# A change to a kernel

A Trainium2 kernel in Tile. Each change is traced through the code before it is run; then its result is given, and at the end why.

## The inputs

From the reference program:

~~~python
kernel_name = 'mk_adaln_ffn_d1_seqx_r2_9d275b'
~~~

The reference program's inputs, by name, type and shape:

~~~text
x: float32 [16, 512, 512]
fside_16xSxS_0: float32 [16, 512, 512]
cond_64: float32 [16, 64]
mask_BxS_bk0: bool [16, 512]
L0_cond_g_in: float32 [512]
L0_cond_null_attn_bias: float32 [16]
L0_cond_Wq: float32 [512, 1024]
L0_cond_Wkv: float32 [512, 128]
L0_cond_Wo: float32 [1024, 512]
L0_cond_g_out: float32 [512]
L0_ffn_norm_weight: float32 [512]
L0_ffn_router_weight: float32 [16, 512]
L0_ffn_router_bias: float32 [16]
L0_ffn_fc1_weight: float32 [16, 2048, 512]
L0_ffn_fc1_bias: float32 [16, 2048]
L0_ffn_fc2_weight: float32 [16, 512, 2048]
L0_ffn_fc2_bias: float32 [16, 512]
~~~

## The kernel

This version passes the check below.

~~~python
from contextlib import ExitStack
import concourse.bass as bass
import concourse.tile as tile
from concourse import mybir
from concourse.masks import make_identity
from concourse._compat import with_exitstack
F32 = mybir.dt.float32
BF16 = mybir.dt.bfloat16
F16 = mybir.dt.float16
I32 = mybir.dt.int32
U8 = mybir.dt.uint8
AF = mybir.ActivationFunctionType
ALU = mybir.AluOpType
AX = mybir.AxisListType
PSUM = bass.MemoryType.PSUM
DRAM = bass.MemoryType.DRAM
P = 128
EPS = 1e-5
BIG = float(2.0**100)
@with_exitstack
def tile_adaln_ffn(
    ctx: ExitStack,
    tc: tile.TileContext,
    x: bass.AP,
    bias: bass.AP,
    null_kv: bass.AP,
    mask: bass.AP,
    g_in: bass.AP,
    null_bias: bass.AP,
    wq: bass.AP,
    wkv: bass.AP,
    wo: bass.AP,
    g_out: bass.AP,
    norm_w: bass.AP,
    router_w: bass.AP,
    router_b: bass.AP,
    fc1: bass.AP,
    fc1_b: bass.AP,
    fc2: bass.AP,
    fc2_b: bass.AP,
    out: bass.AP,
):
    nc = tc.nc
    B, N, D = x.shape
    H = 2 * bias.shape[0]
    DH = null_kv.shape[1]
    E, _, F = fc1.shape
    NT = B * N
    TT = NT // P
    CAP = NT // E
    DC = D // P
    FC = F // P
    QB = N // P
    HP = H // 2
    NC = P // E
    CR = TT // NC
    G = CAP // P
    scale = DH ** -0.5
    assert 2 * DH == P and DC == QB == G == 4 and N == D == CAP == 512
    ext = [P * (q + 1) for q in range(QB)]
    off = [sum(ext[:q]) for q in range(QB)]
    SW = off[-1] + ext[-1]
    PB = 3 * (QB - 1) + QB
    toff = [sum(QB - k for k in range(kb)) for kb in range(QB)]
    TB = SW // P
    SQ = 32
    SN = P // SQ
    x_t = x.rearrange("b n d -> (b n) d")
    out_t = out.rearrange("b n d -> (b n) d")
    dram = ctx.enter_context(tc.tile_pool(name="dram", bufs=1, space=DRAM))
    table = dram.tile([NT, D], F32, name="table")
    gtab = dram.tile([NT, E], F32, name="gtab")
    ctab = dram.tile([E * TT, P], F32, name="ctab")
    keep = ctx.enter_context(tc.tile_pool(name="keep", bufs=1))
    ident = keep.tile([P, P], F32, name="ident")
    make_identity(nc, ident)
    lt = keep.tile([P, E, TT], F32, name="lt")
    ones = keep.tile([P, P], F32, name="ones")
    nc.vector.memset(ones, 1.0)
    same = keep.tile([P, P], F32, name="same")
    same_v = same.rearrange("p (e c) -> p e c", c=NC)
    nc.gpsimd.affine_select(
        out=same_v, in_=ones.rearrange("p (e c) -> p e c", c=NC), pattern=[[-NC, E], [0, NC]],
        compare_op=ALU.is_ge, fill=0.0, base=0, channel_multiplier=1,
    )
    nc.gpsimd.affine_select(
        out=same_v, in_=same_v, pattern=[[NC, E], [0, NC]],
        compare_op=ALU.is_ge, fill=0.0, base=NC - 1, channel_multiplier=-1,
    )
    ahead_of = keep.tile([P, P], F32, name="ahead_of")
    nc.gpsimd.affine_select(
        out=ahead_of, in_=same, pattern=[[1, P]], compare_op=ALU.is_ge, fill=0.0,
        base=-1, channel_multiplier=-1,
    )
    same16 = keep.tile([P, P], F16, name="same16")
    nc.vector.tensor_copy(same16, same)
    ahead16 = keep.tile([P, P], F16, name="ahead16")
    nc.vector.tensor_copy(ahead16, ahead_of)
    bits = keep.tile([P, 31], I32, name="bits")
    for k in range(31):
        nc.vector.memset(bits[:, k : k + 1], 1 << k)
    class Pinned:
        def __init__(self, engine):
            self.engine = engine
        def __getattr__(self, name):
            made = getattr(self.engine, name)
            return lambda *args, **kwargs: tc.keep_in_program_order(made(*args, **kwargs))
    te, ve, se = Pinned(nc.tensor), Pinned(nc.vector), Pinned(nc.scalar)
    with ExitStack() as st:
        const = st.enter_context(tc.tile_pool(name="const", bufs=1))
        work = st.enter_context(tc.tile_pool(name="work", bufs=2))
        xnp = st.enter_context(tc.tile_pool(name="xnp", bufs=QB))
        small = st.enter_context(tc.tile_pool(name="small", bufs=4))
        seq = st.enter_context(tc.tile_pool(name="seq", bufs=2))
        biasp = st.enter_context(tc.tile_pool(name="biasp", bufs=2))
        probs = st.enter_context(tc.tile_pool(name="probs", bufs=2))
        probd = st.enter_context(tc.tile_pool(name="probd", bufs=1))
        probt = st.enter_context(tc.tile_pool(name="probt", bufs=1))
        qap = st.enter_context(tc.tile_pool(name="qap", bufs=2))
        outp = st.enter_context(tc.tile_pool(name="outp", bufs=2 * HP))
        ps_s = st.enter_context(tc.tile_pool(name="ps_s", bufs=4, space=PSUM))
        ps_t = st.enter_context(tc.tile_pool(name="ps_t", bufs=1, space=PSUM))
        ps_m = st.enter_context(tc.tile_pool(name="ps_m", bufs=3, space=PSUM))
        wkv_c = wkv.rearrange("(c p) n -> p c n", p=P)
        wvk_sb = const.tile([P, DC, 2 * DH], F32, name="wvk_sb")
        g_in_sb = const.tile([P, DC], F32, name="g_in_sb")
        wq_sb = const.tile([P, DC, H * DH], F32, name="wq_sb")
        nb_sb = const.tile([P, H], F32, name="nb_sb")
        nn_sb = const.tile([P, H], F32, name="nn_sb")
        vk_col = const.tile([P, 1], F32, name="vk_col")
        nv_col = const.tile([P, 1], F32, name="nv_col")
        wo_sb = const.tile([P, HP, D], F32, name="wo_sb")
        g_out_sb = const.tile([P, D], F32, name="g_out_sb")
        nw_sb = const.tile([P, D], F32, name="nw_sb")
        rw_sb = const.tile([P, DC, E], F32, name="rw_sb")
        rb_sb = const.tile([P, E], F32, name="rb_sb")
        nc.scalar.dma_start(out=g_in_sb, in_=g_in)
        for j in range(2):
            nc.scalar.dma_start(
                out=wvk_sb[:, :, j * DH : (j + 1) * DH], in_=wkv_c[:, :, (1 - j) * DH : (2 - j) * DH]
            )
            nc.scalar.dma_start(
                out=vk_col[j * DH : (j + 1) * DH, :],
                in_=null_kv[1 - j].rearrange("(d o) -> d o", o=1),
            )
        for c in range(DC):
            nc.scalar.dma_start(out=wq_sb[:, c, :], in_=wq[c * P : (c + 1) * P, :])
        nc.scalar.dma_start(out=nb_sb, in_=null_bias.partition_broadcast(P))
        for j in range(2):
            nc.scalar.dma_start(
                out=nv_col[j * DH : (j + 1) * DH, :], in_=null_kv[1].rearrange("(d o) -> d o", o=1)
            )
        nc.scalar.dma_start(out=wo_sb, in_=wo.rearrange("(c p) n -> p c n", p=P))
        nc.scalar.dma_start(out=g_out_sb, in_=g_out.partition_broadcast(P))
        nc.scalar.dma_start(out=nw_sb, in_=norm_w.partition_broadcast(P))
        nc.scalar.dma_start(out=rw_sb, in_=router_w.rearrange("(c p) e -> p c e", p=P))
        nc.scalar.dma_start(out=rb_sb, in_=router_b.partition_broadcast(P))
        mhalf = const.tile([P, 1], F32, name="mhalf")
        nc.vector.memset(mhalf, -0.5)
        one_sb = const.tile([P, P], BF16, name="one_sb")
        nc.vector.memset(one_sb, 0.0)
        for j in range(2):
            nc.vector.memset(one_sb[j * DH : j * DH + 1, :], 1.0)
        kms = []
        for i in range(2):
            km = const.tile([P, N], BF16, name=f"km{i}")
            nc.vector.memset(km, 0.0)
            kms.append(km)
        class Norm:
            def __init__(self, tag):
                self.tag = tag
            def column(self, name, n=1):
                return small.tile([P, n], F32, name=f"{self.tag}_{name}", tag=f"{self.tag}_{name}")
            def inv_sqrt(self, src, mul):
                t = self.column("t")
                ve.tensor_scalar(t, src, mul, EPS, ALU.mult, ALU.add)
                r = self.column("r")
                nc.gpsimd.tensor_tensor(r, t, mhalf, ALU.pow)
                return r
            def measure(self, src):
                self.src = src
                s6 = self.column("s6", nc.vector.BN_STATS_DIM)
                ve.bn_stats(s6, src)
                self.mv = self.column("mv", nc.vector.BN_AGGR_DIM)
                ve.bn_aggr(self.mv, s6)
                self.r = self.inv_sqrt(self.mv[:, 1:2], 1.0)
            def apply(self, dst):
                ve.tensor_scalar(dst, self.src, self.mv[:, 0:1], self.r, ALU.subtract, ALU.mult)
        def load_bias(p):
            bt = biasp.tile([P, 2, SW], F32, name=f"bias_{p}", tag="bias")
            nc.sync.dma_start(out=bt, in_=bias[p % HP])
            for q in range(QB):
                diag = bt[:, :, off[q] + ext[q] - P : off[q] + ext[q]]
                nc.gpsimd.affine_select(
                    out=diag, in_=diag, pattern=[[0, 2], [-1, P]],
                    compare_op=ALU.is_ge, fill=-BIG, base=0, channel_multiplier=1,
                )
            return bt
        class Sequence:
            def __init__(self, b):
                self.b = b
                self.xts, self.xns, self.ots, self.xfs, self.zs, self.zps = {}, {}, [], {}, {}, {}
            def load(self, t):
                b = self.b
                rows = slice(b * N + t * P, b * N + (t + 1) * P)
                xt = work.tile([P, D], F32, name=f"x_{b}_{t}", tag="x")
                nc.sync.dma_start(out=xt, in_=x_t[rows, :])
                nc.sync.dma_start(out=out_t[rows, :], in_=xt)
                self.xts[t] = xt
            def turn(self, t):
                if t == 0:
                    self.xnt = seq.tile([P, DC, N], F32, name=f"xnt_{self.b}", tag="xnt")
                tp = ps_t.tile([P, DC, P], F32, name=f"xtp_{self.b}_{t}", tag="t")
                for c in range(DC):
                    te.transpose(tp[:, c, :], self.xns[t][:, c * P : (c + 1) * P], ident)
                ve.tensor_tensor(
                    self.xnt[:, :, t * P : (t + 1) * P], tp,
                    g_in_sb.unsqueeze(2).to_broadcast([P, DC, P]), ALU.mult,
                )
            def mask(self):
                m8 = small.tile([DH + 1, N], U8, name=f"m8_{self.b}", tag="m8", bufs=1)
                self.km = kms[self.b % 2]
                for r in (0, DH):
                    nc.sync.dma_start(out=m8[r : r + 1, :], in_=mask[self.b : self.b + 1, :])
                for r in (0, DH):
                    ve.tensor_scalar(
                        self.km[r : r + 1, :], m8[r : r + 1, :], BIG, -BIG, ALU.mult, ALU.add
                    )
            def keys_values(self, i):
                if i == 0:
                    self.ka = seq.tile([P, N], F32, name=f"ka_{self.b}", tag="ka")
                    self.vt = seq.tile([DH, N], F32, name=f"vt_{self.b}", tag="vt")
                toks = slice(i * N // 2, (i + 1) * N // 2)
                kp = ps_m.tile([P, N // 2], F32, name=f"kp_{self.b}_{i}", tag="m")
                for c in range(DC):
                    te.matmul(
                        kp, wvk_sb[:, c, :], self.xnt[:, c, toks], start=(c == 0), stop=(c == DC - 1)
                    )
                se.activation(self.ka[DH:, toks], kp[DH:, :], AF.Identity, bias=vk_col[DH:, :])
                ve.tensor_scalar(self.vt[:, toks], kp[:DH, :], vk_col[:DH, :], None, ALU.add)
                nc.sync.dma_start(out=self.ka[:DH, toks], in_=self.ka[DH:, toks])
            def turn_values(self):
                tp = ps_t.tile([P, QB, DH], F32, name=f"vtp_{self.b}", tag="t")
                for t in range(QB):
                    te.transpose(tp[:, t, :], self.vt[:, t * P : (t + 1) * P], ident[:DH, :DH])
                self.vp = seq.tile([P, QB, DH], F32, name=f"vp_{self.b}", tag="vp")
                se.copy(self.vp, tp)
            def project(self, t, i):
                b = self.b
                if i == 0:
                    self.zs[t] = work.tile([P, D], F32, name=f"z_{b}_{t}", tag="z")
                cols = slice(i * D // 2, (i + 1) * D // 2)
                op = ps_m.tile([P, D // 2], F32, name=f"op_{b}_{t}_{i}", tag="m")
                for c in range(HP):
                    te.matmul(
                        op, self.ots[c][:, t * P : (t + 1) * P], wo_sb[:, c, cols],
                        start=(c == 0), stop=(c == HP - 1),
                    )
                    if c == HP // 2 - 1:
                        yield
                se.copy(self.zs[t][:, cols], op)
            def project_part(self, t, cs):
                b = self.b
                op = ps_m.tile([P, D], F32, name=f"opp_{b}_{t}_{cs[0]}", tag="m")
                for c in cs:
                    te.matmul(
                        op, self.ots[c][:, t * P : (t + 1) * P], wo_sb[:, c, :],
                        start=(c == cs[0]), stop=(c == cs[-1]),
                    )
                if cs[0] == 0:
                    self.zps[t] = xnp.tile([P, D], F32, name=f"zp_{b}_{t}", tag="xn")
                    se.copy(self.zps[t], op)
                else:
                    self.zs[t] = self.zps[t]
                    ve.tensor_tensor(self.zs[t], op, self.zps[t], ALU.add)
            def turn_router(self, t):
                b = self.b
                xf = self.xfs.pop(t)
                self.rp = ps_m.tile([P, DC, P], F32, name=f"xfp_{b}_{t}", tag="m")
                for c in range(DC):
                    te.transpose(self.rp[:, c, :], xf[:, c * P : (c + 1) * P], ident)
                self.xft = work.tile([P, DC, P], F32, name=f"xft_{b}_{t}", tag="xft")
                se.copy(self.xft, self.rp)
            def logits(self, t):
                lp = self.rp[:, 0, :E]
                for c in range(DC):
                    te.matmul(
                        lp, self.xft[:, c, :], rw_sb[:, c, :], start=(c == 0), stop=(c == DC - 1)
                    )
                ve.tensor_tensor(lt[:, :, self.b * QB + t], lp, rb_sb, ALU.add)
        class InNorm:
            def __init__(self, sq, t):
                self.sq, self.t, self.norm = sq, t, Norm("ln")
            def a(self):
                self.norm.measure(self.sq.xts.pop(self.t))
            def b(self):
                xn = xnp.tile([P, D], F32, name=f"xn_{self.sq.b}_{self.t}", tag="xn")
                self.norm.apply(xn)
                self.sq.xns[self.t] = xn
            def c(self):
                pass
            d = c
        class OutNorm:
            def __init__(self, sq, t):
                self.sq, self.t, self.norm = sq, t, Norm("lo")
            def a(self):
                self.z = self.sq.zs.pop(self.t)
                self.norm.measure(self.z)
            def b(self, tail=False):
                self.norm.apply(self.z)
                (nc.vector if tail else nc.gpsimd).tensor_tensor(self.z, self.z, g_out_sb, ALU.mult)
            def c(self):
                sq, t = self.sq, self.t
                self.xf = work.tile([P, D], F32, name=f"xf_{sq.b}_{t}", tag="xf")
                ss = small.tile([P, 1], F32, name=f"ss_{sq.b}_{t}", tag="ss")
                se.activation(self.xf, self.z, AF.Square, accum_out=ss)
                self.rr = Norm("rms").inv_sqrt(ss, 1.0 / D)
            def d(self):
                sq, t = self.sq, self.t
                ve.scalar_tensor_tensor(self.xf, self.z, self.rr, nw_sb, ALU.mult, ALU.mult)
                row = sq.b * N + t * P
                nc.sync.dma_start(out=table[row : row + P, :], in_=self.xf)
                sq.xfs[t] = self.xf
        class Pair:
            def __init__(self, sq, hp):
                self.sq, self.hp = sq, hp
                self.name = f"{sq.b}_{hp}"
                self.sps = {}
            def queries(self):
                qp = ps_m.tile([P, N], F32, name=f"qp_{self.name}", tag="m")
                for c in range(DC):
                    te.matmul(
                        qp, wq_sb[:, c, self.hp * P : (self.hp + 1) * P], self.sq.xnt[:, c, :],
                        start=(c == 0), stop=(c == DC - 1),
                    )
                    if c == DC // 2 - 1:
                        yield
                self.qa = qap.tile([P, N], F32, name=f"qa_{self.name}", tag="qa")
                se.activation(self.qa, qp, AF.Copy, scale=scale)
            def scores(self, *blocks):
                sq = self.sq
                sps = [
                    ps_s.tile([P, N], F32, name=f"sp_{self.name}_{j}_{blocks[0]}", tag="s")
                    for j in range(2)
                ]
                halves = [slice(j * DH, (j + 1) * DH) for j in range(2)]
                at = 0
                for q in blocks:
                    w = ext[q]
                    for j in range(2):
                        te.matmul(
                            sps[j][:, at : at + w], one_sb[halves[j], :], sq.km[halves[j], :w],
                            start=True, stop=False,
                        )
                    for j in range(2):
                        te.matmul(
                            sps[j][:, at : at + w], self.qa[halves[j], q * P : (q + 1) * P],
                            sq.ka[halves[j], :w], start=False, stop=True,
                        )
                    self.sps[q] = [sps[j][:, at : at + w] for j in range(2)]
                    at += w
            def reduce(self, q, bias_t):
                if q == QB - 1:
                    self.pt = probs.tile([P, 2, PB, P], F32, name=f"p_{self.name}", tag="p")
                    self.nm = small.tile([P, 2, QB], F32, name=f"nm_{self.name}", tag="nm")
                    self.sm = small.tile([P, 2, QB], F32, name=f"sm_{self.name}", tag="sm")
                def blocks(a):
                    return a.rearrange("p (k c) -> p k c", c=P)
                for j in range(2):
                    h = 2 * self.hp + j
                    ve.tensor_tensor_reduce(
                        out=self.row(j, q), in0=blocks(self.sps[q][j]),
                        in1=blocks(bias_t[:, j, off[q] : off[q] + ext[q]]),
                        scale=-1.0, scalar=nn_sb[:, h : h + 1], op0=ALU.add, op1=ALU.min,
                        accum_out=self.nm[:, j, q : q + 1],
                    )
            def row(self, j, q):
                return self.pt[:, j, q : q + 3 * q + 1 : 3, :]
            def exps(self, q):
                for j in range(2):
                    cols = self.row(j, q)
                    se.activation(
                        cols, cols, AF.Exp, bias=self.nm[:, j, q : q + 1], scale=-1.0,
                        accum_out=self.sm[:, j, q : q + 1],
                    )
            def sums(self):
                hp = self.hp
                ne = small.tile([P, 2, QB], F32, name=f"ne_{self.name}", tag="ne")
                ve.tensor_tensor(
                    ne, self.nm, nb_sb[:, 2 * hp : 2 * hp + 2].unsqueeze(2).to_broadcast([P, 2, QB]),
                    ALU.add,
                )
                se.activation(ne, ne, AF.Exp)
                ve.tensor_tensor(self.sm, self.sm, ne, ALU.add)
                self.rs = small.tile([P, 2, QB], F32, name=f"rs_{self.name}", tag="rs")
                ve.reciprocal(self.rs, self.sm)
            def normalize(self, *qs):
                for q in qs:
                    for j in range(2):
                        cols, r = self.row(j, q), self.rs[:, j, q : q + 1]
                        if q > 1:
                            se.activation(cols, cols, AF.Copy, scale=r)
                        else:
                            ve.tensor_scalar_mul(cols, cols, r)
            def turn(self):
                sq = probd.tile([P, SN, 2, TB, SQ], F32, name=f"sq_{self.name}", tag="sq")
                self.ptt = probt.tile([P, SN, 2, TB, SQ], F32, name=f"pt_{self.name}", tag="pt")
                for at, to, n in ((0, 0, 7), (8, 7, 2), (12, 9, 1)):
                    for j in range(2):
                        ve.transpose(
                            sq[:, :, j, to : to + n, :].rearrange("p b n i -> p n b i"),
                            self.pt[:, j, at : at + n, :].rearrange("p n (b i) -> p n b i", i=SQ),
                        )
                for a in range(SN):
                    for b in range(SN):
                        nc.sync.dma_start(
                            out=self.ptt[b * SQ : (b + 1) * SQ, a], in_=sq[a * SQ : (a + 1) * SQ, b]
                        )
            def turn_last(self):
                self.ptt = probt.tile([P, SN, 2, TB, SQ], F32, name=f"pt_{self.name}", tag="pt")
                for j in range(2):
                    for i, kbs in enumerate(((0,), (1,), (2, 3))):
                        todo = [(kb, q) for kb in kbs for q in range(kb, QB)]
                        pool, tag = ((ps_t, "t"), (ps_s, "s"))[i % 2]
                        tp = pool.tile([P, len(todo), P], F32, name=f"tp_{j}_{i}", tag=tag)
                        for n, (kb, q) in enumerate(todo):
                            te.transpose(tp[:, n, :], self.pt[:, j, 3 * kb + q, :], ident)
                        to = toff[kbs[0]]
                        dst = self.ptt[:, :, j, to : to + len(todo), :].rearrange("p a n i -> p n a i")
                        src = tp.rearrange("p n (a i) -> p n a i", i=SQ)
                        if i % 2 == 0:
                            se.copy(dst, src)
                        else:
                            ve.tensor_copy(dst, src)
            def attend(self):
                ap = ps_m.tile([P, N], F32, name=f"ap_{self.name}", tag="m")
                for kb in range(QB):
                    for j in range(2):
                        te.matmul(
                            ap[j * DH : (j + 1) * DH, kb * P :], self.sq.vp[:, kb, :],
                            self.ptt[:, :, j, toff[kb] : toff[kb] + QB - kb, :].rearrange(
                                "p a n i -> p n a i"
                            ),
                            start=(kb == 0), stop=(kb == QB - 1),
                        )
                ot = outp.tile([P, N], F32, name=f"ot_{self.name}", tag="ot")
                se.activation(ot, ap, AF.Identity, bias=nv_col)
                self.sq.ots.append(ot)
        def steps(*parts):
            for part in parts:
                if hasattr(part, "__next__"):
                    yield from part
                else:
                    part()
                yield
        def some(todo, n=None):
            while n is None or n > 0:
                if next(todo, todo) is todo:
                    return
                n = None if n is None else n - 1
        seqs = {b: Sequence(b) for b in range(B)}
        end = B - 1
        halves, norms, routes, first, ins, loads = {}, {}, {}, {}, {}, {}
        early = HP - 3
        for b in range(B):
            at = b * HP
            if b:
                beside = (
                    {1: (0,), 2: (1,), 3: (2,), 4: (3,), 5: (4, 5), 6: (6,), 7: (7,)} if b < end
                    else {1: (0, 1), 2: (2, 3), 3: (4, 5), 4: (6, 7)}
                )
                for k, hs in beside.items():
                    halves[at + k] = [(b - 1, h) for h in hs]
                for t, k in enumerate((3, 5, 6, 8) if b < end else (2, 3, 4, 5)):
                    norms[at + k] = (b - 1, t)
                for t, k in enumerate((4, 6, 7, 10) if b < end else (3, 4, 5, 6)):
                    routes[at + k] = (b - 1, t)
            if b + 1 <= end:
                ts, ks, v = ((0, 1, 2, 3), (2, 4), 5) if b else ((1, 2, 3, 4), (3, 5), 6)
                for t, k in enumerate(ts):
                    first.setdefault(at + k, []).append(lambda b=b, t=t: seqs[b + 1].turn(t))
                for i, k in enumerate(ks):
                    first.setdefault(at + k, []).append(lambda b=b, i=i: seqs[b + 1].keys_values(i))
                first.setdefault(at + v, []).append(lambda b=b: seqs[b + 1].turn_values())
                first.setdefault(at + 4, []).append(lambda b=b: seqs[b + 1].mask())
            if b + 2 <= end:
                for t, k in enumerate((1, 2, 4, 7) if b else (4, 5, 6, 7)):
                    ins[at + k] = [(b + 2, t)]
        ins[0], ins[1] = [(1, 0), (1, 1)], [(1, 2), (1, 3)]
        for p, tiles in ins.items():
            loads.setdefault(max(p - 2, -1), []).extend(tiles)
        for t in range(QB):
            seqs[0].load(t)
        biases = {0: load_bias(0)}
        ve.tensor_scalar_mul(vk_col, vk_col, -1.0)
        ve.tensor_scalar_mul(nn_sb, nb_sb, -1.0)
        seqs[0].mask()
        for pair in ((0, 1), (2, 3)):
            begun = [InNorm(seqs[0], t) for t in pair]
            for n in begun:
                n.a()
            for n in begun:
                n.b()
        for t in range(QB):
            seqs[0].turn(t)
        for i in range(2):
            seqs[0].keys_values(i)
        seqs[0].turn_values()
        ahead = Pair(seqs[0], 0)
        some(ahead.queries())
        for b, t in loads.get(-1, ()):
            seqs[b].load(t)
        now, behind, turned = None, None, None
        for p in range(B * HP + 1):
            b, hp = divmod(p, HP)
            now, ahead = ahead, None
            if p + 1 < B * HP:
                biases[p + 1] = load_bias(p + 1)
                ahead = Pair(seqs[(p + 1) // HP], (p + 1) % HP)
            for c, t in loads.get(p, ()):
                seqs[c].load(t)
            bt = biases.pop(p, None)
            chains = [InNorm(seqs[c], t) for c, t in ins.get(p, ())]
            if p in norms:
                chains.append(OutNorm(seqs[norms[p][0]], norms[p][1]))
            second = steps(*[seqs[c].project(*divmod(h, 2)) for c, h in halves.get(p, ())])
            asked = ahead.queries() if ahead else steps()
            if now:
                now.scores(3)
                now.scores(2, 0)
                now.reduce(3, bt)
                now.exps(3)
            if turned:
                turned.attend()
            if now:
                now.reduce(2, bt)
                now.reduce(0, bt)
                now.exps(2)
                now.exps(0)
                if behind:
                    behind.turn()
            else:
                behind.turn_last()
            some(asked, 1)
            if now:
                now.scores(1)
            some(asked)
            for n in chains:
                n.a()
            if now:
                now.reduce(1, bt)
                now.exps(1)
            for n in chains:
                n.b()
            if now:
                now.sums()
            if p in routes:
                seqs[routes[p][0]].turn_router(routes[p][1])
            some(second, 1)
            for part in first.get(p, ()):
                part()
            if now:
                now.normalize(3, 2, 1, 0)
            for n in chains:
                n.c()
            some(second, 2)
            if p in routes:
                seqs[routes[p][0]].logits(routes[p][1])
            some(second)
            for t in {HP - 2: (0,), HP - 1: (1,), HP: (2, 3)}.get(p - end * HP, ()):
                seqs[end].project_part(t, range(early))
            for n in chains:
                n.d()
            if not now:
                behind.attend()
            turned, behind = behind, now
        last = seqs[end]
        ve = nc.vector
        se = nc.scalar
        for t in range(QB):
            last.project_part(t, range(early, HP))
            n = OutNorm(last, t)
            n.a()
            n.b(tail=True)
            n.c()
            n.d()
        for t in range(QB):
            last.turn_router(t)
            last.logits(t)
    wp1 = ctx.enter_context(tc.tile_pool(name="wp1", bufs=4))
    wp2 = ctx.enter_context(tc.tile_pool(name="wp2", bufs=6))
    rt = ctx.enter_context(tc.tile_pool(name="rt", bufs=1))
    FQ = 4
    FW = F // 2 // FQ
    def weights(e):
        w1, w2 = [], []
        for i in range(FQ):
            w = wp1.tile([P, DC, 2, FW], F32, name=f"w1_{e}_{i}", tag="w1")
            for h in range(2):
                at = h * F // 2 + i * FW
                nc.sync.dma_start(
                    out=w[:, :, h, :], in_=fc1[e, :, at : at + FW].rearrange("(c p) f -> p c f", p=P)
                )
            w1.append(w)
        for i in range(FQ):
            w = wp2.tile([P, FC // FQ, D], F32, name=f"w2_{e}_{i}", tag="w2")
            nc.sync.dma_start(
                out=w, in_=fc2[e, i * (F // FQ) : (i + 1) * (F // FQ), :].rearrange("(c p) d -> p c d", p=P)
            )
            w2.append(w)
        return w1, w2
    blk = rt.tile([P, E, G], F32, name="blk")
    ridx = rt.tile([P, E, G], I32, name="ridx")
    slot = rt.tile([P, G], F32, name="slot")
    nc.gpsimd.iota(slot, pattern=[[P, G]], base=0, channel_multiplier=1,
                   allow_small_or_imprecise_dtypes=True)
    e64 = rt.tile([P, E, G], F32, name="e64")
    nc.gpsimd.iota(e64, pattern=[[TT, E], [0, G]], base=0, channel_multiplier=0,
                   allow_small_or_imprecise_dtypes=True)
    b1_sb = rt.tile([P, E, FC], F32, name="b1_sb")
    nc.sync.dma_start(out=b1_sb, in_=fc1_b.rearrange("p (e c) -> p e c", e=E))
    sel = rt.tile([P, CR, P], F32, name="sel")
    gate = rt.tile([P, E, TT], F32, name="gate")
    first = weights(0)
    xg_p = ctx.enter_context(tc.tile_pool(name="xg_p", bufs=2))
    sp = ctx.enter_context(tc.tile_pool(name="sp", bufs=2))
    hid = ctx.enter_context(tc.tile_pool(name="hid", bufs=FC))
    yp = ctx.enter_context(tc.tile_pool(name="yp", bufs=3))
    te, ve = Pinned(nc.tensor), Pinned(nc.vector)
    def find(e):
        cg = sp.tile([P, G, P], F32, name=f"cg_{e}", tag="cg")
        for g in range(G):
            nc.gpsimd.indirect_dma_start(
                out=cg[:, g, :], out_offset=None, in_=ctab[:, :],
                in_offset=bass.IndirectOffsetOnAxis(ap=ridx[:, e, g : g + 1], axis=0),
            )
        return cg
    def fetch(e, cg):
        ve.tensor_tensor(cg, cg, slot.unsqueeze(2).to_broadcast([P, G, P]), ALU.is_le)
        wi = sp.tile([P, G], F32, name=f"wi_{e}", tag="wi")
        ve.tensor_reduce(wi, cg, AX.X, ALU.add)
        tok = sp.tile([P, G], I32, name=f"tok_{e}", tag="tok", bufs=3)
        ve.scalar_tensor_tensor(tok, blk[:, e, :], float(P), wi, ALU.mult, ALU.add)
        xg = xg_p.tile([P, G, D], F32, name=f"xg_{e}", tag="xg")
        for g in range(G):
            nc.gpsimd.indirect_dma_start(
                out=xg[:, g, :], out_offset=None, in_=table[:, :],
                in_offset=bass.IndirectOffsetOnAxis(ap=tok[:, g : g + 1], axis=0),
            )
        return tok, xg
    with ExitStack() as st:
        big = st.enter_context(tc.tile_pool(name="big", bufs=1))
        sm = st.enter_context(tc.tile_pool(name="sm", bufs=2))
        ps_c = st.enter_context(tc.tile_pool(name="ps_c", bufs=2, space=PSUM))
        ps_w = st.enter_context(tc.tile_pool(name="ps_w", bufs=2, space=PSUM))
        CN = CR * P
        l2 = big.tile([P, CR, P], F32, name="l2")
        lt_v = lt.rearrange("p e (c r) -> p (e c) r", r=CR)
        for i in range(CR // 4):
            tp = ps_w.tile([P, 4, P], F32, name=f"ltp_{i}", tag="w")
            for r in range(4):
                nc.tensor.transpose(tp[:, r, :], lt_v[:, :, 4 * i + r], ident)
            if i % 2 == 0:
                nc.scalar.copy(l2[:, 4 * i : 4 * i + 4, :], tp)
            else:
                nc.vector.tensor_copy(l2[:, 4 * i : 4 * i + 4, :], tp)
        l2 = l2.rearrange("p r i -> p (r i)")
        def count(flags, than, op, red):
            nc.vector.tensor_scalar(flags, l2, than, None, op, ALU.add, accum_out=red)
        gt = sel.rearrange("p r i -> p (r i)")
        cand = None
        for k in range(31, -1, -1):
            red = sm.tile([P, 1], F16, name=f"red_{k}", tag="red")
            count(gt, 0.0 if cand is None else cand.bitcast(F32), ALU.is_ge, red)
            cnt = ps_c.tile([P, 1], F32, name=f"cnt_{k}", tag="cnt")
            nc.tensor.matmul(cnt, same16, red, start=True, stop=True)
            nxt = sm.tile([P, 1], I32, name=f"cand_{k}", tag="cand", bufs=3)
            if cand is None:
                nc.vector.tensor_scalar(nxt, cnt, float(CAP), -1.0, ALU.is_lt, ALU.mult)
                nc.vector.tensor_tensor(nxt, nxt, bits[:, 30:31], ALU.bitwise_xor)
            else:
                if k > 0:
                    up = sm.tile([P, 1], I32, name=f"up_{k}", tag="up")
                    nc.vector.tensor_tensor(up, cand, bits[:, k - 1 : k], ALU.bitwise_xor)
                else:
                    up = cand
                back = sm.tile([P, 1], I32, name=f"back_{k}", tag="back")
                nc.vector.tensor_scalar(
                    back, cnt, float(CAP), float(1 << k), ALU.is_lt, ALU.mult
                )
                nc.vector.tensor_tensor(nxt, up, back, ALU.bitwise_xor)
            cand = nxt
        thr = cand.bitcast(F32)
        eq = big.tile([P, CN], F32, name="eq")
        red2 = sm.tile([P, 2], F16, name="red2")
        count(gt, thr, ALU.is_gt, red2[:, 0:1])
        count(eq, thr, ALU.is_equal, red2[:, 1:2])
        offp = ps_c.tile([P, 3], F32, name="offp", tag="offp", bufs=1)
        nc.tensor.matmul(offp[:, 0:2], ahead16, red2, start=True, stop=True)
        nc.tensor.matmul(offp[:, 2:3], same16, red2[:, 0:1], start=True, stop=True)
        offs = sm.tile([P, 2], F32, name="offs")
        nc.vector.tensor_copy(offs, offp[:, 0:2])
        room = sm.tile([P, 1], F32, name="room")
        nc.vector.tensor_scalar(room, offp[:, 2:3], -1.0, float(CAP), ALU.mult, ALU.add)
        one_v = ones[:, 0:1].to_broadcast([P, CN])
        s_gt = l2
        ve.tensor_tensor_scan(s_gt, one_v, gt, 0.0, ALU.mult, ALU.add)
        s_eq = big.tile([P, CN], F32, name="s_eq")
        ve.tensor_tensor_scan(s_eq, one_v, eq, 0.0, ALU.mult, ALU.add)
        upto = big.tile([P, CR, P], F32, name="upto")
        upto_f = upto.rearrange("p r i -> p (r i)")
        ve.tensor_scalar(upto_f, s_eq, offs[:, 1:2], room, ALU.add, ALU.min)
        ve.scalar_tensor_tensor(upto_f, s_gt, offs[:, 0:1], upto_f, ALU.add, ALU.add)
        ctab_v = ctab.rearrange("(p r) i -> p (r i)", r=CR)
        nc.sync.dma_start(out=ctab_v[0:NC, :], in_=upto_f[0:NC, :])
        nc.scalar.dma_start(out=ctab_v[NC:, :], in_=upto_f[NC:, :])
        spread = l2.rearrange("p (i r) -> p i r", r=CR)
        def tile_ends(es):
            n = es.stop - es.start
            rows = slice(es.start * NC, es.stop * NC)
            ve.tensor_tensor(
                spread[:, rows, :], ident[:, rows].unsqueeze(2).to_broadcast([P, n * NC, CR]),
                upto[:, :, P - 1].unsqueeze(1).to_broadcast([P, n * NC, CR]), ALU.mult,
            )
            ends = ps_w.tile([P, n, TT], F32, name=f"ends_{es.start}", tag="w")
            te.matmul(
                ends, ones, spread[:, rows, :].rearrange("p (e c) r -> p e (c r)", c=NC),
                start=True, stop=True,
            )
            return ends
        def slot_tiles(e, ends):
            flags = hid.tile([P, G, TT], F32, name=f"flags_{e}", tag="h")
            ve.tensor_tensor(
                flags, ends.unsqueeze(1).to_broadcast([P, G, TT]),
                slot.unsqueeze(2).to_broadcast([P, G, TT]), ALU.is_le,
            )
            ve.tensor_reduce(blk[:, e, :], flags, AX.X, ALU.add)
            ve.tensor_tensor(ridx[:, e, :], blk[:, e, :], e64[:, e, :], ALU.add)
        slot_tiles(0, tile_ends(slice(0, 1))[:, 0, :])
        cg = find(0)
        groups = []
        for es in (slice(1, E // 2), slice(E // 2, E)):
            ends = tile_ends(es)
            kept = yp.tile([P, es.stop - es.start, TT], F32, name=f"kept_{es.start}", tag="y")
            nc.scalar.copy(kept, ends)
            groups.append((es, kept))
        ve.tensor_scalar(s_eq, s_eq, offs[:, 1:2], room, ALU.add, ALU.is_le)
        ve.tensor_tensor(eq, eq, s_eq, ALU.mult)
        ve.tensor_tensor(gt, gt, eq, ALU.add)
        slot_tiles(1, groups[0][1][:, 0, :])
        here = fetch(0, cg)
    xe_p = ctx.enter_context(tc.tile_pool(name="xe_p", bufs=1))
    up = ctx.enter_context(tc.tile_pool(name="up", bufs=2))
    ps_x = ctx.enter_context(tc.tile_pool(name="ps_x", bufs=1, space=PSUM))
    ps_a = ctx.enter_context(tc.tile_pool(name="ps_a", bufs=2, space=PSUM))
    ps_r = ctx.enter_context(tc.tile_pool(name="ps_r", bufs=3, space=PSUM))
    def other_slot_tiles(i):
        es, kept = groups[i]
        for g in range(G):
            flags = sp.tile([P, es.stop - es.start, TT], F32, name=f"flags_{i}_{g}", tag="cg")
            ve.tensor_scalar(flags, kept, slot[:, g : g + 1], None, ALU.is_le)
            ve.tensor_reduce(blk[:, es, g], flags, AX.X, ALU.add)
        ve.tensor_tensor(ridx[:, es, :], blk[:, es, :], e64[:, es, :], ALU.add)
    def over_e(a):
        return a.unsqueeze(1).to_broadcast([P, E, TT])
    def shares():
        top = sp.tile([P, TT], F32, name="top", bufs=1)
        ve.tensor_reduce(top, lt.rearrange("p e t -> p t e"), AX.X, ALU.max)
        ve.tensor_tensor(gate, lt, over_e(top), ALU.subtract)
        nc.scalar.activation(gate, gate, AF.Exp)
        yield
        gate_v = gate.rearrange("p e (c r) -> p r (e c)", r=CR)
        for i in range(CR // 4):
            tp = ps_x.tile([P, 4, P], F32, name=f"selp_{i}", tag="x")
            for r in range(4):
                te.transpose(tp[:, r, :], sel[:, 4 * i + r, :], ident)
            part = gate_v[:, 4 * i : 4 * i + 4, :]
            ve.tensor_tensor(part, part, tp, ALU.mult)
        yield
        gs = sp.tile([P, TT], F32, name="gs", bufs=1)
        ve.tensor_reduce(gs, gate.rearrange("p e t -> p t e"), AX.X, ALU.add)
        none = sp.tile([P, TT], F32, name="none", bufs=1)
        ve.tensor_scalar(none, gs, 0.0, None, ALU.is_equal)
        ve.tensor_tensor(gs, gs, none, ALU.add)
        ve.reciprocal(gs, gs)
        share = sp.tile([P, TT, E], F32, name="share", bufs=1)
        ve.tensor_tensor(share.rearrange("p t e -> p e t"), gate, over_e(gs), ALU.mult)
        nc.gpsimd.dma_start(out=gtab.rearrange("(t p) e -> p t e", p=P), in_=share)
        yield
    HC, HD, HT = FC // 2, DC // 2, CAP // 2
    class Expert:
        def __init__(self, e, ws):
            self.e = e
            self.w1, self.w2 = ws
            self.sums, self.hs = {}, {}
            self.b2 = sp.tile([P, D], F32, name=f"b2_{e}", tag="b2")
            nc.sync.dma_start(out=self.b2, in_=fc2_b[e].partition_broadcast(P))
        def turn(self, g):
            if g == 0:
                self.xe = xe_p.tile([P, DC, CAP], F32, name=f"xe_{self.e}", tag="xe")
            tp = ps_x.tile([P, DC, P], F32, name=f"xgp_{self.e}_{g}", tag="x")
            for c in range(DC):
                te.transpose(tp[:, c, :], self.xg[:, g, c * P : (c + 1) * P], ident)
            dst = self.xe[:, :, g * P : (g + 1) * P]
            if self.e == 0 and g % 2 == 1:
                nc.scalar.copy(dst, tp)
            else:
                ve.tensor_copy(dst, tp)
        def slot_sums(self):
            b = [[self.xe[:, i * HD : (i + 1) * HD, j * HT : (j + 1) * HT] for j in range(2)]
                 for i in range(2)]
            t = xe_p.tile([P, 4, HD, HT], F32, name=f"xt_{self.e}", tag="xt")
            t1, t2, t3, t4 = [t[:, i] for i in range(4)]
            ve.tensor_tensor(t1, b[0][1], b[0][0], ALU.subtract)
            ve.tensor_tensor(t2, b[1][1], t1, ALU.subtract)
            ve.tensor_tensor(t3, b[1][1], b[0][1], ALU.subtract)
            ve.tensor_tensor(t4, b[1][0], t2, ALU.subtract)
            self.b, self.t = b, (t1, t2, t3, t4)
        def weight_sums(self, i):
            w = self.w1[i]
            a = [[w[:, k * HD : (k + 1) * HD, h] for k in range(2)] for h in range(2)]
            t = wp1.tile([P, 4, HD, FW], F32, name=f"ws_{self.e}_{i}", tag="ws", bufs=3)
            s1, s2, s3, s4 = [t[:, i] for i in range(4)]
            ve.tensor_tensor(s1, a[1][0], a[1][1], ALU.add)
            ve.tensor_tensor(s2, s1, a[0][0], ALU.subtract)
            ve.tensor_tensor(s3, a[0][0], a[1][0], ALU.subtract)
            ve.tensor_tensor(s4, a[0][1], s2, ALU.subtract)
            self.sums[i] = a, (s1, s2, s3, s4)
        def first_layer(self, f):
            i, k = divmod(f, HC // FQ)
            a, (s1, s2, s3, s4) = self.sums[i]
            b, (t1, t2, t3, t4) = self.b, self.t
            cols = slice(k * P, (k + 1) * P)
            name = f"{self.e}_{f}"
            def product(out, w, x, start=True):
                for c in range(HD):
                    te.matmul(
                        out, w[:, c, cols], x[:, c, :],
                        start=start and c == 0, stop=(c == HD - 1), skip_group_check=not start,
                    )
            def bank(pool, tag):
                return pool.tile([P, HT], F32, name=f"{tag}_{name}_{len(self.hs)}", tag=tag)
            pa, pb, pc = bank(ps_a, "pa"), bank(ps_r, "r"), bank(ps_a, "pc")
            product(pa, a[0][0], b[0][0])
            product(pb, s2, t2)
            u2 = up.tile([P, HT], F32, name=f"u2_{name}", tag="u2")
            nc.scalar.copy(u2, pa)
            ve.tensor_tensor(u2, u2, pb, ALU.add)
            product(pc, s1, t1)
            pd = bank(ps_r, "r")
            product(pd, s3, t3)
            u3 = up.tile([P, HT], F32, name=f"u3_{name}", tag="u3")
            ve.tensor_tensor(u3, u2, pd, ALU.add)
            low = hid.tile([P, CAP], F32, name=f"h_{self.e}_{f}", tag="h")
            high = hid.tile([P, CAP], F32, name=f"h_{self.e}_{HC + f}", tag="h")
            ve.tensor_tensor(high[:, HT:], u3, pc, ALU.add)
            pe = bank(ps_r, "r")
            product(pe, a[1][1], t4)
            ve.tensor_tensor(high[:, :HT], u3, pe, ALU.add)
            product(pa, a[0][1], b[1][0], start=False)
            product(pc, s4, b[1][1], start=False)
            ve.tensor_tensor(low[:, HT:], u2, pc, ALU.add)
            lb, hb = [b1_sb[:, self.e, h * HC + f : h * HC + f + 1] for h in range(2)]
            nc.scalar.activation(high, high, AF.Gelu, bias=hb)
            nc.scalar.activation(low[:, :HT], pa, AF.Gelu, bias=lb)
            nc.scalar.activation(low[:, HT:], low[:, HT:], AF.Gelu, bias=lb)
            self.hs[f], self.hs[HC + f] = low, high
        def second_layer(self, g, between=None):
            py = ps_r.tile([P, D], F32, name=f"py_{self.e}_{g}", tag="r")
            for f in range(FC):
                i, k = divmod(f, FC // FQ)
                te.matmul(
                    py, self.hs[f][:, g * P : (g + 1) * P], self.w2[i][:, k, :],
                    start=(f == 0), stop=(f == FC - 1),
                )
                if between and f == HC - 1:
                    between()
            y = yp.tile([P, D], F32, name=f"ye_{self.e}_{g}", tag="y")
            ve.tensor_tensor(y, py, self.b2, ALU.add)
            ve.tensor_scalar_mul(y, y, self.gg[:, g, self.e : self.e + 1])
            nc.gpsimd.indirect_dma_start(
                out=out_t, out_offset=bass.IndirectOffsetOnAxis(ap=self.tok[:, g : g + 1], axis=0),
                in_=y[:, :], in_offset=None, compute_op=ALU.add,
            )
    now = Expert(0, first)
    now.tok, now.xg = here
    now.weight_sums(0)
    for g in range(G):
        now.turn(g)
    now.slot_sums()
    share = shares()
    for e in range(E):
        nxt, todo = None, {}
        if e + 1 < E:
            cg = find(e + 1)
            nxt = Expert(e + 1, weights(e + 1))
        def next_tokens():
            if nxt:
                nxt.tok, nxt.xg = fetch(e + 1, cg)
        def gates():
            now.gg = sp.tile([P, G, E], F32, name=f"gg_{e}", tag="gg")
            for g in range(G):
                nc.gpsimd.indirect_dma_start(
                    out=now.gg[:, g, :], out_offset=None, in_=gtab[:, :],
                    in_offset=bass.IndirectOffsetOnAxis(ap=now.tok[:, g : g + 1], axis=0),
                )
        def sums(i):
            return lambda: now.weight_sums(i)
        def some_share():
            next(share)
        after = (
            {0: (sums(1),), 1: (some_share,), 2: (sums(2),), 3: (sums(3),), 4: (some_share,),
             5: (some_share, gates), 6: (next_tokens,)} if e == 0
            else {0: (gates,), 2: (sums(3),), 4: (next_tokens,)}
        )
        for f in range(HC):
            now.first_layer(f)
            for part in after.get(f, ()):
                part()
        for g in range(G):
            def beside():
                if e == 0 and g < 2:
                    other_slot_tiles(g)
                if nxt and g < G // 2:
                    nxt.turn(2 * g)
                elif nxt and g == G // 2:
                    nxt.slot_sums()
                if nxt and g > 0:
                    nxt.weight_sums(g - 1)
            now.second_layer(g, beside)
            if nxt and g < G // 2:
                nxt.turn(2 * g + 1)
        now = nxt
def kernel(**inputs):
    import numpy as np
    import concourse.bacc as bacc
    from concourse.bass_utils import run_bass_kernel_spmd as run
    def a(name):
        return np.asarray(inputs[name])
    E, F, D = a("L0_ffn_fc1_weight").shape
    bias = a("fside_16xSxS_0")
    bias = bias.reshape(bias.shape[0] // 2, 2, -1, P, bias.shape[2])
    bias = np.concatenate(
        [bias[:, :, q, :, : P * (q + 1)] for q in range(bias.shape[2])], axis=-1
    ).transpose(0, 2, 1, 3)
    given = [
        ("x", a("x")),
        ("bias", bias),
        ("null_kv", a("cond_64")),
        ("mask", a("mask_BxS_bk0")),
        ("g_in", a("L0_cond_g_in").reshape(-1, P).T),
        ("null_bias", a("L0_cond_null_attn_bias")),
        ("wq", a("L0_cond_Wq")),
        ("wkv", a("L0_cond_Wkv")),
        ("wo", a("L0_cond_Wo")),
        ("g_out", a("L0_cond_g_out")),
        ("norm_w", a("L0_ffn_norm_weight")),
        ("router_w", a("L0_ffn_router_weight").T),
        ("router_b", a("L0_ffn_router_bias")),
        ("fc1", a("L0_ffn_fc1_weight").transpose(0, 2, 1)),
        ("fc1_b", a("L0_ffn_fc1_bias").reshape(E * F // P, P).T),
        ("fc2", a("L0_ffn_fc2_weight").transpose(0, 2, 1)),
        ("fc2_b", a("L0_ffn_fc2_bias")),
    ]
    nc = bacc.Bacc("TRN2", target_bir_lowering=False, num_devices=1)
    arrays, args = {}, []
    for name, value in given:
        value = np.ascontiguousarray(value)
        arrays[f"in_{name}_dram"] = value
        args.append(
            nc.dram_tensor(
                f"in_{name}_dram", value.shape, mybir.dt.from_np(value.dtype), kind="ExternalInput"
            ).ap()
        )
    args.append(
        nc.dram_tensor("out_0_dram", a("x").shape, mybir.dt.float32, kind="ExternalOutput").ap()
    )
    with tile.TileContext(nc) as tc:
        tile_adaln_ffn(tc, *args)
    r = run(nc, [arrays], core_ids=[0])
    return r.results[0]["out_0_dram"]
~~~

## The check

Each version is built for the chip and then run in the instruction-level simulator with its race detector on. The run must end, and the outputs must be finite and agree with the reference within bounds. A version can fail by a data race, a semaphore race, a deadlock, NaN or inf, wrong values, a read of memory that it has not written, or a refusal by the build. The simulator fills memory that was never written with NaN and refuses most reads of bytes that still belong to an earlier tile. Tile gives a tile its slot at its first write; tiles of one tag take their slots in the order in which the code first writes them, while other ready work may be reordered; a deadlock over slots is found when the kernel is built.

## Change 1, to the kernel above

~~~diff
--- before.py
+++ after.py
@@ -530,9 +530,6 @@
                 now.scores(2, 0)
                 now.reduce(3, bt)
                 now.exps(3)
-            if turned:
-                turned.attend()
-            if now:
                 now.reduce(2, bt)
                 now.reduce(0, bt)
                 now.exps(2)
@@ -544,6 +541,8 @@
             some(asked, 1)
             if now:
                 now.scores(1)
+            if turned:
+                turned.attend()
             some(asked)
             for n in chains:
                 n.a()
~~~

### Trace

1. Hunk one removes `if turned: turned.attend()` from between `now.exps(3)` and `now.reduce(2, bt)`, and the two `if now:` blocks merge. Hunk two puts `turned.attend()` after `behind.turn()` / `behind.turn_last()`, after `some(asked, 1)` and `now.scores(1)`, before the rest of `asked`. Buffers concerned: `ptt` (pool `probt`, tag "pt", bufs=1), `ap` (`ps_m`, tag "m", bufs=3), `ot` (`outp`, 16 slots), `vp`, and the PE and ScalarE orders pinned by `keep_in_program_order`.

2. The branch structure: is the `else` still attached to `if now`? The merged block ends with `if behind: behind.turn()` nested inside, then `else: behind.turn_last()`. It runs only at p = B*HP, where `now` is None. So the branches are the same.

3. First trips. At p=0 `turned` and `behind` are None. At p=1 `behind` is pair 0, and its `turn()` writes the first `ptt`. At p=2 `turned` is pair 0 and `behind` is pair 1, so `behind.turn()` writes a second `ptt` while the attend of pair 0, which reads the first, is now written later.

4. Does p=2 block? `probt` has one slot. The 16 `nc.sync.dma_start(out=self.ptt...)` of pair 1 wait until pair 0's tile is released, hence until pair 0's attend matmuls. The VectorE transposes write `sq` (`probd`, bufs=1), whose earlier readers are pair 0's DMAs, already able to finish. The DMAs are issued through `nc.sync`, which is not a `Pinned` engine, so they may stand back while other ready work proceeds. Attend of pair 0 follows on PE the first half of `qp` and `scores(1)`; neither needs pair 1's `ptt`. The chain ends; only overlap is lost.

5. PSUM in the same trip: `qp` is opened with start, then `ap` is written between its halves. They are different tiles, so different banks, and a start flag clears bits only in its own bank and written quadrants, as the Trainium skill's PSUM page states. `ps_m` needs `qp` and `ap`, two of three slots; older ones are drained by ScalarE work ahead. `scores(1)` takes two "s" slots released by `reduce(3)`, pinned earlier. This is harmless.

6. Readers of `ots`: at p = b*HP+1 the attend appends pair 7 of the previous sequence. `project` is a generator that runs from `some(second, 1)`, still later than the new place. The list index `ots[c]` is therefore present.

7. Last trip, p = B*HP. `behind` is the last pair, `turned` the one before it, whose `ptt` was written by `turn()` at the previous p. Now `behind.turn_last()` comes first. It creates a new "pt" tile, and for j=0:
   - i=0: four `te.transpose` into `tp` from `ps_t` (tag "t", bufs=1), then `se.copy(dst, src)`, the first write of the new `ptt`.
   - i=1: three transposes into `ps_s`, then `ve.tensor_copy`.
   - i=2: three transposes into `ps_t` tag "t" again, then `se.copy`.

8. Can the i=0 copy run? It needs the only "pt" slot, held by `turned.ptt`. That tile's readers are the matmuls of `turned.attend()`, now written after every transpose of `turn_last`.

9. Can those matmuls run ahead? They go through `te = Pinned(nc.tensor)`, as do the transposes, so PE order puts them after the i=2 transposes. The i=2 transposes need the single `ps_t` slot, released only after the i=0 `se.copy` has read it. The cycle: copy i=0 → slot "pt" → attend of `turned` → PE order after transposes i=2 → slot "t" → copy i=0. No other tile or engine choice breaks it: `te` and `se` become unpinned only after the loop.

10. Was the cycle absent before? With attend first, its matmuls preceded the transposes on PE, needed only the finished `turned.ptt`, and freed "pt" before the first copy. The moved lines thus create it.

11. Weighing: the ordinary trips merely serialize. The last trip closes a slot cycle on every schedule that keeps the pinned order, and the scheduler meets it while building, before any value exists. No race or stale read comes earlier, since slot release orders the `ptt` reuse. The forecast is a deadlock over slots found at the build, in `turn_last`.

Verdict before the run: it deadlocks (chance of passing: 4 in 100).

### Result

The version deadlocked.

~~~text
DeadlockException: Deadlock detected!
Tile pt_15_7_19205 (needed by I-19211, InstTensorCopy from kernel.py::107) is waiting for a slot of tag 'pt' of pool 'probt' (bufs=1); all of that tag's slots are held by pt_15_6_19139.
Tile tp_0_2_19217 (needed by I-19218, InstMatmult from kernel.py::107) is waiting for a slot of tag 't' of pool 'ps_t' (bufs=1); all of that tag's slots are held by tp_0_0_19206.
If the tiles on a line above must be live at the same time, raise bufs= for their tag or give some of them another tag.
  line 977, in kernel: with tile.TileContext(nc) as tc:
~~~

## Trying a fix

Step 9 found it: pt_15_7_19205 is the new `ptt` that the i=0 copy I-19211 needs, pt_15_6_19139 is `turned.ptt`, and tp_0_2_19217 waits for tp_0_0_19206. Only the last trip needs `turned.attend()` before `turn_last()`; ordinary trips can keep the move.

~~~diff
--- before.py
+++ after.py
@@ -538,9 +538,10 @@
                     behind.turn()
             else:
+                turned.attend()
                 behind.turn_last()
             some(asked, 1)
             if now:
                 now.scores(1)
-            if turned:
+            if now and turned:
                 turned.attend()
             some(asked)
~~~

In the last trip the attend of pair 15_6 now precedes all transposes of `turn_last` on TensorE and frees the "pt" slot, as in the passing kernel. `if now and turned` prevents a second append to `ots`. The remaining risk is the later attend in ordinary trips: `ap` beside a half-finished `qp` takes two of three "m" slots. The message blocks only on sequence 15's last pair, which suggests that earlier trips scheduled. A race hidden there is unlikely. Chance of passing: 95 in 100.

The patched version passed the check.

The run confirms that the last-trip order closed the cycle, and that ordinary trips pass with `attend` after `scores(1)`. It was not run on a chip. The patch removes the cycle itself. It gives up the move in the last trip alone, where `turned.attend()` returns ahead of `behind.turn_last()`. `if now and turned:` keeps that attend from being issued twice. The code shows no second place to mend.

## Why change 1 failed

When all slots of a tag are held, its next tile can be first written only after the last uses of a tile that holds one. Here the tag has one slot. If those uses are pinned on an engine behind work that itself waits for that write, no order exists. The rule comes from the code's `bufs=1` pools and pinned order, and from the message.

In the original kernel `attend` stood ahead of `turn_last`, so its matmuls could free "pt" before the first copy.

On a chip. The build stops while the instructions are being ordered, so no program exists and nothing reaches a chip.

The trace in hindsight. The forecast was right, by the right cause. Steps 7 to 9 decided it; the counts of four, three and three transposes recount correctly. Step 9 is false in "`te` and `se` become unpinned only after the loop": the code resets `ve` and `se`, while `te` stays `Pinned`. Step 5 is false in "older ones are drained by ScalarE work ahead": tag "m" tiles are also read by VectorE, in `keys_values`, `logits` and `project_part`. Step 10 is false in "needed only the finished `turned.ptt`": attend also reads `vp` and takes an "m" slot. None touches the cycle. The failing run settles that the last trip deadlocks. The patched version's pass bears out step 4: the ordinary trips are workable with `turn` ahead of the later attend.

To carry over. When a consumer is moved past a producer of the same tag, and that tag's slots can all be held at that point, check the branch taken on the last trip as well, and follow the pinned engine order through every other tag whose slots can all be held there.
